# A change to a kernel

A Trainium2 kernel in raw Bass for eight cores. Each change is traced through the code before it is run; then its result is given, and at the end why.

## The inputs

From the reference program:

~~~python
kernel_name = 'mk_decoder_postln_d2_seqx_r8_70b428'
~~~

The reference program's inputs, by name, type and shape, before any split over the cores:

~~~text
x: float32 [8, 256, 128]
ctx_1024: float32 [8, 512, 128]
L0_attn_Wq: float32 [128, 128]
L0_attn_bq: float32 [128]
L0_attn_Wk: float32 [128, 128]
L0_attn_bk: float32 [128]
L0_attn_Wv: float32 [128, 128]
L0_attn_bv: float32 [128]
L0_attn_Wo: float32 [128, 128]
L0_attn_norm_w: float32 [8]
L0_xattn_Wq: float32 [128, 128]
L0_xattn_bq: float32 [128]
L0_xattn_Wk: float32 [128, 128]
L0_xattn_bk: float32 [128]
L0_xattn_Wv: float32 [128, 128]
L0_xattn_bv: float32 [128]
L0_xattn_Wo: float32 [128, 128]
L0_xattn_bo: float32 [128]
L0_ffn_w1: float32 [512, 128]
L0_ffn_conv_w: float32 [512, 1, 3]
L0_ffn_conv_b: float32 [512]
L0_ffn_w2: float32 [128, 512]
L1_attn_wq: float32 [128, 128]
L1_attn_wk: float32 [128, 128]
L1_attn_wv: float32 [128, 128]
L1_attn_wgq: float32 [128, 64]
L1_attn_wgk: float32 [128, 64]
L1_attn_wgv: float32 [128, 64]
L1_attn_r_out_w: float32 [64, 128]
L1_attn_gate_local_w: float32 [16, 8]
L1_attn_gate_remote_w: float32 [16, 8]
L1_attn_w_out: float32 [128, 128]
L1_xattn_ln_g: float32 [128]
L1_xattn_ln_b: float32 [128]
L1_xattn_cln_g: float32 [128]
L1_xattn_cln_b: float32 [128]
L1_xattn_Wq: float32 [128, 1024]
L1_xattn_Wkv: float32 [128, 128]
L1_xattn_Wo: float32 [1024, 128]
L1_xattn_Wff1: float32 [128, 1024]
L1_xattn_Wff2: float32 [512, 128]
L1_ffn_up: float32 [8, 256, 128]
L1_ffn_gate: float32 [8, 256, 128]
L1_ffn_down: float32 [8, 128, 256]
L1_ffn_router: float32 [8, 128]
L1_ffn_w_up_s: float32 [256, 128]
L1_ffn_w_gate_s: float32 [256, 128]
L1_ffn_w_down_s: float32 [128, 256]
~~~

## The kernel

This version passes the check below. Parts that the changes do not touch are left out, as marked.

~~~python
from contextlib import ExitStack
import numpy as np
import concourse.bass as bass
from concourse import mybir
F32 = mybir.dt.float32
F16 = mybir.dt.float16
BF16 = mybir.dt.bfloat16
ALU = mybir.AluOpType
ACT = mybir.ActivationFunctionType
AX = mybir.AxisListType
NCORES, S, D, SC = 8, 256, 128, 512
P = 128
NT = S // P
NK = SC // P
# ... lines 15 to 22 left out
XH, XD = 16, 64
NP = XH // 2
FFC = HID // P
NE, EH = 8, 256
# ... lines 27 to 34 left out
LAYER = sum(UNITS)
LATENT_BANK = (7, 0)
RING = 6
LAG = (3, 3, 2, 2, 2, 5)
CAUSAL_LAG = (1, 2)
PER_GROUP = (1, 2)
def unit(L, t, i):
    g, kt = (i, 0) if t == 0 else (i // 2, i % 2 if L < 2 else 1 - i % 2)
    return LAYER * L + UNITS[0] * t + i, g, kt, WIN if (L, t, kt) == (2, 1, 0) else P
ON_POOL = (10, 170)
def on_pool(t, i):
# ... lines 46 to 52 stand in the diff
        if on_diagonal(t_, i_):
            causal_made[on_pool(t_, i_)] += 1
            CAUSAL_COUNT[t_, i_] = causal_made[on_pool(t_, i_)]
HEAD_STEP = HG * ROWS + DH
# ... lines 57 to 63 stand in the diff
AT_10 = (0, 1, 2, 3, 4, 4, 5, 5)
AT_11 = (0, 3, 2, 8, 0, 1, 3, 3, 9)
def units_before(L, t):
    return LAYER * L + UNITS[0] * t
def groups_before(L, t):
    return NG * (NT * (L - 1) + t)
def tile(t):
    return slice(t * P, t * P + P)
def spans(columns):
    at, n = {}, 0
    for name, width in columns:
# ... lines 75 to 77 left out
W_LOADS = (
    [("qkv0", 384), ("o0", 128)],
    [("k1", 128), ("v1", 128), ("q1", 128), ("o1", 128), ("cols", 6)],
    [("q2", 128), ("k2", 128), ("v2", 128), ("gq", 64), ("gk", 64), ("gv", 64), ("rout", 128), ("o2", 128)],
    [("xk", 128), ("xv", 64), ("xq", XH * XD), ("xo", XH * XD), ("ff1", 2 * HID), ("ff2", HID)],
    [("router", NE), ("ugs", 2 * EH), ("downs", 2 * D), ("ug", NE * 2 * EH), ("down", 2 * NE * D)],
# ... lines 84 to 89 left out
C_COLS = [("cos", NT * DH), ("sin", NT * DH), ("head", HG), ("one", 1),
          ("latm", NLH), ("idx", NE), ("tri", P)]
C_AT, C_ALL = spans(C_COLS)
def decoder_program(nc, x, ctx, w, w12, rows, convrows, cst, out):
    with ExitStack() as st:
# ... lines 95 to 100 left out
        sig = Signals()
# ... lines 102 to 111 left out
        area = [sb(f"AREA{n}", [P, width]) for n, width in enumerate((4096, 4096, 3072, 3072, 2048))]
# ... lines 113 to 124 left out
        W2Q = sb("W2Q", [P, HID // P, D], BF16)
        TERN = view(0, 5 * HID, [2, HID])
        wsum = sb("wsum", [P, 2])
# ... lines 128 to 131 left out
        ones = sb("ones", [P, P])
# ... lines 133 to 138 left out
        GPROD = sb("GPROD", [P, 2, D])
        def weight(name):
            a, b = W_AT[name]
            return W[:, a:b]
# ... lines 143 to 151 left out
        XIN = sb("XIN", [P, NT, D])
        CTX = sb("CTX", [P, NK, D])
        CN = sb("CN", [P, NK, D])
        X = sb("X", [P, NT, D])
        Y = sb("Y", [P, NT, D])
        XN = sb("XN", [P, NT, D])
        XT = sb("XT", [P, S])
        ZT = sb("ZT", [P, S])
        XNT = sb("XNT", [P, S])
# ... lines 161 to 163 left out
        QK = view(1, 0 * 512, [NT, 2 * D])
        QR = view(1, 1 * 512, [NT, 2 * D])
        SQ = view(1, 2 * 512, [NT, 2 * D])
        QS = view(2, 0, [NT, 2 * D])
        ROT = view(1, 3 * 512, [NT, 2 * D])
# ... lines 169 to 177 left out
        V0 = sb("V0", [P, NT, D])
# ... lines 179 to 203 left out
        VX = sb("VX", [P, NK, XD])
        QHI = view(1, 0, [NP, 2 * S], F16)
        QX = view(1, 2048, [NP, 2 * S], F16)
        NMW = sb("NMW", [P, NP, 4], F16)
        PX = view(0, 0, [2, NK, 512])
        XS = VP[1][:].rearrange("p t n -> p (t n)")[:, 0:1024].rearrange("p (b n) -> p b n", b=2)
        ONE16 = sb("ONE16", [P, 2, XD], F16)
        XR = V0[:].rearrange("p t n -> p (t n)")
        OT = view(2, 0, [NP, S])
        FTH = view(3, 2048, [FFC, S])
        FF = view(2, 2048, [FFC, S])
        OHB = sb("OHB", [P, NT, NE], BF16)
        XM = view(3, 0, [NE, S])
# ... lines 217 to 220 left out
        HME = view(0, 0, [2, NE, S])
        warm_up = sb("warm_up", [P, 1])
        LN_LIFT = sb("LN_LIFT", [P, 1])
        RNDS = sb("RNDS", [P, 2])
        SM = sb("SM", [P, 512])
        PS = st.enter_context(nc.psum_tensor("PS", [P, 8, 512], F32))
        def bank(k, lo=0, n=512):
            return PS[:, k, lo:lo + n]
        def sm(a, n):
            return SM[:, a:a + n]
        STATS, MV, VAR, VAR2, RSTD, RSTD2 = 0, 36, 48, 54, 486, 492
        SSUM, RMS2, QMAX = 64, 128, 416
        AMAX, INV, SCALE, DESCALE = 192, 194, 196, 198
# ... lines 234 to 239 stand in the diff
        FF_BANK = (0, 0, 2, 0)
        QUERIES, KEYS_ = range(2)
        KEY_QUERY, QUERY_KEY0, QUERY_KEY1 = range(3)
        def q_bank(c):
            return 5 if c == 1 else 0
        def value_bank(c):
            return 1 if c == NP - 1 else 5
        def sum_bank(c):
            return 3 if c == NP - 1 else value_bank(c)
        def halves(a, part):
# ... lines 250 to 252 left out
        def _(sp):
# ... lines 254 to 270 left out
            for t in range(NT):
                sp.wait_ge(sig["out"], t + 1)
                sp.dma_start(out[:, t, :], X[:, t, :]).then_inc(sig["stored"], 16)
            sp.wait_ge(sig["stored"], 16 * NT)
        @block.tensor
        def _(pe):
# ... lines 277 to 279 left out
            def single(name):
                done_once[0] += 1
                assert SINGLE_PS[name] == done_once[0]
                return sig["single_ps"], 1
            def nothing():
                pass
            def transpose_tiles(src, k, name, ready, counts):
                for t in range(NT):
                    pe.wait_ge(sig[ready], counts[t])
                    ins = tr(bank(k, t * P, P), src[:, t, :], ident[:])
                ins.then_inc(sig[name], 1)
# ... lines 291 to 299 left out
            def keep_warm(place, k=None):
                n = scored[0]
                if FILL.get(place) and k is None and n >= 2:
                    pe.wait_ge(sig["p"], n - 1)
                for _ in range(FILL.get(place, 0)):
                    mm(bank(4 + n % 2 if k is None else k, 0, P), identb[:], identb[:], start=True, stop=True)
# ... lines 306 to 373 left out
            def square_scales():
# ... lines 375 to 378 left out
                ins.then_inc(*single("rmsT"))
# ... lines 380 to 386 left out
            def attention(L, t, side=(), at=()):
                lag, weighed = LAG[2 * L + t], 0
                for i in range(UNITS[t] + lag):
                    keep_warm((L, t, i))
# ... lines 391 to 400 left out
            def out_project(L, t):
                o, w_ = bank(t, P, P), weight(("o0", "o1", "o2")[L])
# ... lines 403 to 410 left out
            def x_transpose(t, ready, n):
                transpose_tile(X, t, "xT_ps", ready, t + 1)
            def queries1(t):
                pe.wait_ge(sig["xT"], 2 + t + 1)
                mm(bank(t, P, P), weight("q1"), XT[:, tile(t)], start=True, stop=True).then_inc(sig["qc_ps"], 1)
# ... lines 416 to 424 left out
            def to_ffn(t):
                return [nothing, lambda: out_project(1, t), lambda: transpose_tile(Y, t, "xsT_ps", "xs", t + 1)]
# ... lines 427 to 436 left out
            keep_warm("start")
# ... lines 438 to 441 left out
            for t in range(NT):
                keep_warm(("qkv", t))
                pe.wait_ge(sig["xT"], t + 1)
                mm(bank(2 + t, 0, 384), XT[:, tile(t)], weight("qkv0"), start=True, stop=True).then_inc(sig["qkv_ps"], 1)
            transpose_tiles(CTX, 6, "cT_ps", "ctx_in", (16, 16))
            def stacks(t):
                keep_warm(("stacks", t))
                pe.wait_ge(sig["ident"], 2)
                pe.wait_ge(sig["qe" if t == 0 else "qe_pool"], 1)
                for n, e in enumerate((QE, KE)):
# ... lines 452 to 454 left out
            def keys1():
# ... lines 456 to 458 left out
                mm(bank(2, 0, S), weight("k1"), CTXT[:], start=True, stop=True).then_inc(*single("kc"))
            def key_stack(t):
                pe.wait_ge(sig["kc"], 1)
# ... lines 462 to 464 left out
            def values1():
                pe.wait_ge(sig["qkT"], 4)
                for t in range(NT):
                    ins = mm(bank(1, t * P, P), CTXT[:, tile(t)], weight("v1"), start=True, stop=True)
                ins.then_inc(*single("v1"))
            def weight_sums():
                pe.wait_ge(sig["wabs"], 1)
                pe.wait_ge(sig["v1"], 1)
                mm(bank(1, 0, 2), ones[:], wsum[:], start=True, stop=True).then_inc(*single("wsum"))
# ... lines 474 to 483 left out
            keep_warm(("ffn", 1))
# ... lines 485 to 489 left out
            for k in range(NK):
                ins = tr(bank(6, k * P, P), CN[:, k, :], ident[:])
            ins.then_inc(*single("cnT"))
# ... lines 493 to 496 left out
                ins.then_inc(sig["hT_ps"], 1)
            keep_warm(("ffn", 2))
            turn_hidden(0)
            pe.wait_ge(sig["cnT"], 1)
            pe.wait_ge(sig["w_in3"], 16)
            mm(bank(7), weight("xk"), CNT[:], start=True, stop=True).then_inc(*single("xk"))
            turn_hidden(1)
            pe.wait_ge(sig["w2q"], 1)
            for t in range(NT):
                pe.wait_ge(sig["hT"], t + 1)
                for c in range(FFC):
                    ins = mm(bank(t, 0, P), HT[:, t, c * P:c * P + P], W2Q[:, c, :], start=c == 0, stop=c == FFC - 1)
                ins.then_inc(sig["f_ps"], 1)
# ... lines 510 to 515 stand in the diff
                mm(bank(t, P, P), weight("q2"), XT[:, tile(t)], start=True, stop=True)
                mm(bank(t, 2 * P, P), weight("k2"), XT[:, tile(t)], start=True, stop=True).then_inc(sig["qc_ps"], 1)
            def query_stack2(t):
                pe.wait_ge(sig["qc"], 2 + t + 1)
                stack(t, QUERIES, t).then_inc(sig["q_ps"], 1)
            def key_stack2(t):
                pe.wait_ge(sig["qc"], 2 + t + 1)
                pe.wait_ge(*((sig["ks2"], 1) if t else (sig["xkv"], 1)))
                stack(6, KEYS_, t).then_inc(sig["k_ps"], 1)
            def values2(t):
                pe.wait_ge(sig["wg"], 1)
                pe.wait_ge(sig["q"], 2 + t + 1)
                mm(bank(t, 0, P), XT[:, tile(t)], weight("v2"), start=True, stop=True)
                for a in range(2):
                    ins = mm(bank(t, P + a * P, P), WGT[:, a, :], XT[:, tile(t)], start=True, stop=True)
                ins.then_inc(sig["v2_ps"], 1)
            def latent_stacks():
                pe.wait_ge(sig["xp"], 1)
                pe.wait_ge(sig["xkl"], 1)
                mm(PS[0:64, 7, 0:S], weight("gq"), XT[:], start=True, stop=True)
                mm(PS[0:64, 7, S:S + NL], weight("gk"), XP[:, 0:NL], start=True, stop=True)
                mm(PS[:, 7, S + NL:S + 2 * NL], XP[:], weight("gv"), start=True, stop=True).then_inc(*single("g"))
# ... lines 538 to 557 left out
            def latent_out():
                pe.wait_ge(sig["remT"], NT)
                mm(bank(LATENT_BANK[1], 0, S), weight("rout")[0:64, :], REMT[:], start=True, stop=True).then_inc(sig["rem2_ps"], 1)
# ... lines 561 to 563 left out
            keep_warm(("window", 0))
# ... lines 565 to 630 left out
            def first_wide_q(t):
                pe.wait_ge(sig["xnT"], t + 1)
                mm(bank(FIRST_Q_BANK[t], t * P, P), weight("xq")[:, 0:P], XNT[:, tile(t)], start=True, stop=True).then_inc(sig["xq0_ps"], 1)
            def wide_q(c):
                if c > 1:
                    pe.wait_ge(sig["ql"], 1 if c == 2 else c)
                mm(bank(q_bank(c), 0, S), weight("xq")[:, c * P:c * P + P], XNT[:], start=True, stop=True).then_inc(sig["xq_ps"], 1)
# ... lines 638 to 648 left out
            def wide_max_pair(c, m):
# ... lines 650 to 652 left out
                for k, keys in enumerate((KHL, KHX)):
                    rows_ = slice(XD * k, XD * k + XD)
# ... lines 655 to 661 left out
            def wide_scores(c, kt):
                n = NK * c + kt
# ... lines 664 to 671 left out
            def wide_weigh(c):
                pe.wait_ge(sig["px"], NK * c + NK)
                if 0 < c < NP - 1:
                    pe.wait_ge(sig["oT"], c)
                for kt in range(NK):
                    for h in range(2):
                        ins = mm(PS[h * XD:(h + 1) * XD, value_bank(c), 0:S], VX[:, kt, :], PX[:, c % 2, kt, h * S:h * S + S],
                                 start=kt == 0, stop=kt == NK - 1, skip_group_check=True)
                ins.then_inc(sig["pvx_ps"], 1)
            def wide_sums(c):
                pe.wait_ge(sig["xsum"], c + 1)
                for part, one in enumerate((ONE16[:, 0].bitcast(BF16), ONE16[:, 1])):
                    for h in range(2):
                        ins = mm(PS[h * XD:(h + 1) * XD, sum_bank(c), S:2 * S], one, halves(XS[:, c % 2], part)[:, h * S:h * S + S],
                                 start=part == 0, stop=part == 1, skip_group_check=True)
                ins.then_inc(sig["den_ps"], 1)
            def wide_out(c):
                pe.wait_ge(sig["oT"], c + 1)
                for t in range(NT):
                    mm(bank(7, t * P, P), OT[:, c, t * P:t * P + P], weight("xo")[:, c * P:c * P + P],
                       start=c == 0 and t == 0, stop=False, skip_group_check=True)
            def wide_ff(i):
                if i == 0:
                    pe.wait_ge(sig["ql"], NP)
                elif i == 2:
                    pe.wait_ge(sig["xmax"], 4 * NP)
# ... lines 698 to 700 left out
                mm(bank(o, 0, S), weight("ff1")[:, i * P:i * P + P], XNT[:], start=True, stop=True)
                mm(bank(o, S, S), weight("ff1")[:, HID + i * P:HID + i * P + P], XNT[:], start=True, stop=True).then_inc(sig["ff_ps"], 1)
            def wide_ff_out(i):
                pe.wait_ge(sig["ff"], i + 1)
                for t in range(NT):
                    ins = mm(bank(7, t * P, P), FF[:, i, t * P:t * P + P], weight("ff2")[:, i * P:i * P + P],
# ... lines 707 to 710 left out
            for n, step in enumerate(to_wide(1)):
                keep_warm(("to_wide", n))
# ... lines 713 to 715 left out
            keep_warm("wide")
# ... lines 717 to 721 left out
            for c in range(NP):
# ... lines 723 to 725 left out
                if c + 1 < NP:
# ... lines 727 to 730 left out
                if c + 2 < NP:
                    wide_q(c + 2)
                else:
                    wide_ff(c + 2 - NP)
                wide_scores(c, 2)
                wide_scores(c, 3)
                if c + 1 < NP:
# ... lines 738 to 744 left out
                if c + 1 < NP:
                    wide_row(c + 1)
                if c >= 2:
                    wide_out(c - 2)
            wide_ff(3)
            wide_sums(NP - 1)
            wide_weigh(NP - 1)
            wide_ff_out(0)
            wide_ff_out(1)
            wide_out(NP - 2)
            wide_ff_out(2)
# ... lines 756 to 779 stand in the diff
                        if i == 0 and part == 0 and e % 2 == 0:
                            pe.wait_ge(sig["xm"], e // 2 + 1)
                        ins = mm(bank(i, part * S, S), weight("ug")[:, e * 512 + c * P:e * 512 + c * P + P], XM[:, e, :],
                                 start=e == 0, stop=e == NE - 1)
                    if i == 0 and part == 0:
                        shared_up(3).then_inc(*single("us"))
                ins.then_inc(sig["ug_ps"], 1)
                if i == 0:
                    pe.wait_ge(sig["hs"], 1)
                    for t in range(NT):
                        for c in range(2):
                            mm(bank(2 + t, 0, P), HS[:, c, t * P:t * P + P], weight("downs")[:, c * D:c * D + D],
                               start=c == 0, stop=False, skip_group_check=True)
            keep_warm("hidden5", 0)
            for c in range(2):
                for t in range(NT):
                    for e in range(NE):
                        pe.wait_ge(sig["hme"], c * NE // 2 + e // 2 + 1)
                        ins = mm(bank(2 + t, 0, P), HME[:, c, e, tile(t)], weight("down")[:, (c * NE + e) * D:(c * NE + e + 1) * D],
                                 start=False, stop=c == 1 and e == NE - 1, skip_group_check=True)
# ... lines 800 to 802 left out
        def _(act):
            f = nc.scalar.activation
            did = Steps("act_step")
            def nothing():
                pass
            def copy_xT(n, t=None):
                act.wait_ge(sig["xT_ps"], n)
                if t is None:
                    f(XT[:], bank(0, 0, S), ACT.Copy).then_inc(*did("xT"))
                else:
                    f(XT[:, tile(t)], bank(t, 0, P), ACT.Copy).then_inc(*did("xT"))
# ... lines 814 to 829 left out
            def copy_queries(k, n, t):
                act.wait_ge(sig["q_ps"], n)
                f(QT[:, :, tile(t)], bank(k).rearrange("p (g n) -> p g n", g=NG), ACT.Copy).then_inc(*did("q"))
# ... lines 833 to 835 left out
            def copy_xsT(t):
                act.wait_ge(sig["xsT_ps"], t + 1)
                f(XST[:, 1 + t * P:1 + t * P + P], bank(t, 0, P), ACT.Copy).then_inc(*did("xsT"))
# ... lines 839 to 844 left out
            def high_queries(t):
                act.wait_ge(sig["roped" if t == 0 else "roped_pool"], 1)
                for n, (e, parts) in enumerate(((KE, slice(0, 2)), (QE, slice(0, 3, 2)))):
                    f(e[:, t].rearrange("p h (a e) -> p h a e", e=DH)[:, :, parts, :],
                      QR[:, t, (1 - n) * D:(2 - n) * D].rearrange("p (h e) -> p h e", e=DH).unsqueeze(2).to_broadcast([P, NH, 2, DH]),
                      ACT.Copy).then_inc(*did("qkhi"))
# ... lines 851 to 853 left out
            def stacks(t):
                act.wait_ge(sig["qkT_ps"], t + 1)
                for n, dst in ((1, K0), (0, Q0)):
                    f(dst[:, :, tile(t)], bank(t).bitcast(F16)[:, n * 512:n * 512 + 512].rearrange("p (g n) -> p g n", g=NG),
                      ACT.Copy).then_inc(*did("qkT"))
            def high_keys():
                act.wait_ge(sig["single_ps"], SINGLE_PS["kc"])
# ... lines 861 to 864 left out
            def square_scales():
                act.wait_ge(sig["single_ps"], SINGLE_PS["rmsT"])
                f(RMST[:], bank(0, 0, S), ACT.Copy).then_inc(*did("rmsT"))
            high_queries(0)
            act.wait_ge(sig["cT_ps"], 1)
            f(CTXT[:], bank(6, 0, S), ACT.Copy).then_inc(*did("cT"))
# ... lines 871 to 881 left out
                f(TH[:, t], bank(2 + t), ACT.Tanh, scale=0.5).then_inc(*did("th"))
            act.wait_ge(sig["hscale"], 1)
            f(U[:, 0, :], U[:, 0, :], ACT.Identity, scale=sm(SCALE, 1), bias=RNDS[:, 0:1]).then_inc(*did("rounded"))
            act.wait_ge(sig["rounded"], 1)
            f(HQ[:, 0, :], U[:, 0, :], ACT.Identity, bias=RNDS[:, 1:2]).then_inc(*did("hq_act"))
            act.wait_ge(sig["single_ps"], SINGLE_PS["cnT"])
            f(CNT[:], bank(6), ACT.Identity, scale=column(2), bias=column(3)).then_inc(*did("cnT"))
            for t in range(NT):
                act.wait_ge(sig["hT_ps"], t + 1)
                f(HT[:, t, :], bank(4 + t).bitcast(BF16)[:, 0:512], ACT.Copy).then_inc(*did("hT"))
            act.wait_ge(sig["single_ps"], SINGLE_PS["xk"])
# ... lines 893 to 899 stand in the diff
            def gates2(t):
                act.wait_ge(sig["v2"], t + 1)
                f(GATE[:, :, tile(t)], bank(t, P, 2 * P).rearrange("p (a n) -> p a n", a=2), ACT.Tanh, scale=0.5).then_inc(*did("gate"))
            def second_keys():
                act.wait_ge(sig["k_ps"], 4)
                f(KS[:, :, tile(1)], bank(6).rearrange("p (g n) -> p g n", g=NG), ACT.Identity, bias=const("one")).then_inc(*did("ks2_act"))
            def second_key_stacks():
                act.wait_ge(sig["ks2_act"], 1)
                for j in range(HG):
                    f(K4[0][:, j, :, tile(1)], KS[:, :, tile(1)], ACT.Identity, scale=const("head")[:, j:j + 1]).then_inc(
# ... lines 910 to 913 left out
            def latent_copy(t):
                act.wait_ge(sig["lpT_ps"], t + 1)
                f(LPT[:, t], bank(LATENT_BANK[t]), ACT.Copy).then_inc(*did("lpT"))
            def latent_back(t):
                act.wait_ge(sig["remT_ps"], t + 1)
                f(REMT[:, tile(t)], PS[0:64, LATENT_BANK[t], 0:P], ACT.Copy).then_inc(*did("remT"))
            def normed(t):
                act.wait_ge(sig["xnT_ps"], t + 1)
                f(XNT[:, tile(t)], bank(t, 0, P), ACT.Identity, scale=column(0), bias=column(1)).then_inc(*did("xnT"))
            def to_wide(t):
                return [nothing, nothing, lambda: normed(t)]
            def latent_queries():
                act.wait_ge(sig["latkv"], 1)
                f(GQT[:], PS[0:64, 7, 0:S], ACT.Copy).then_inc(*did("gqT"))
# ... lines 928 to 957 left out
            def high_half(c, h, k, part, name):
                for to in range(2):
                    f(QHI[to * XD:(to + 1) * XD, c, h * S + part.start:h * S + part.stop], PS[h * XD:(h + 1) * XD, k, part], ACT.Copy).then_inc(
# ... lines 961 to 973 left out
            def wide_row(c):
                act.wait_ge(sig["row_ps"], c + 1)
                f(QX[0:1, c, :], PS[0:1, 6, :], ACT.Copy).then_inc(*did("row"))
            def wide_exp(c, kt):
                act.wait_ge(sig["sx_ps"], NK * c + kt + 1)
# ... lines 979 to 981 left out
                f(PX[:, c % 2, kt, :], bank(3 + (NK * c + kt) % 2), ACT.Exp, scale=float(XD) ** -0.5, bias=LN_LIFT[:]).then_inc(*did("px"))
# ... lines 983 to 986 left out
            wide_row(0)
            for c in range(NP):
                for kt in range(NK):
                    if kt == 2:
                        if c + 2 < NP:
                            wide_high(c + 2)
                        else:
                            wide_tanh(c + 2 - NP)
                    wide_exp(c, kt)
                if c + 1 < NP:
# ... lines 997 to 1002 stand in the diff
            for i in range(2):
                act.wait_ge(sig["ug_ps"], i + 1)
                f(THM[:, i, :], bank(i, S, S), ACT.Tanh, scale=0.5).then_inc(*did("thm"))
        @block.gpsimd
        def _(pool):
            g_ = nc.gpsimd
            did = Steps("pool_step")
            def settle():
                pool.wait_ge(*did.latest())
            for m in (ident, identb, ident16):
# ... lines 1013 to 1023 left out
            g_.memset(ones[:], 1.0).then_inc(*did("pool_set"))
            g_.memset(VP[0][:], 0.0).then_inc(*did("vp_set"))
            def inverse_root(width, b=0, again=False):
                pool.wait_ge(sig["var"], did.count.get("rstd", 0) + 1)
                if again:
                    g_.tensor_tensor(sm(RSTD2 + b, width), sm(VAR2 + b, width), powm[:, 0:width], ALU.pow).then_inc(*did("rstd2"))
                g_.tensor_tensor(sm(RSTD + b, width), sm(VAR + b, width), powm[:, 0:width], ALU.pow).then_inc(*did("rstd"))
# ... lines 1031 to 1081 left out
            def rotated():
# ... lines 1083 to 1091 left out
                g_.tensor_tensor(QR[:, 1], QR[:, 1], ROT[:, 1], ALU.add).then_inc(*did("roped_pool"))
                settle()
                qq, kk = (QR[:, 1, a * D:a * D + D].rearrange("p (h e) -> p h e", e=DH) for a in range(2))
# ... lines 1095 to 1103 left out
            def ternary(n):
                pool.wait_ge(sig["wcl"], 1)
                t = TERN[:, n, :]
                g_.tensor_scalar(t, RAW12[:, n * HID:(n + 1) * HID], wcl[:, 2 + n:3 + n], ROUND, ALU.mult, ALU.add).then_inc(*did())
                settle()
                g_.tensor_scalar(t, t, -ROUND, 1.0, ALU.add, ALU.min).then_inc(*did())
# ... lines 1110 to 1120 left out
            inverse_root(NK, CTX_BLOCK)
# ... lines 1122 to 1127 left out
            def wide_sums(c):
                if c >= 2:
                    pool.wait_ge(sig["den_ps"], c - 1)
                pool.wait_ge(sig["px"], NK * c + 2)
                g_.tensor_tensor(XS[:, c % 2], PX[:, c % 2, 0], PX[:, c % 2, 1], ALU.add).then_inc(*did())
                for kt in range(2, NK):
                    settle()
                    pool.wait_ge(sig["px"], NK * c + kt + 1)
                    g_.tensor_tensor(XS[:, c % 2], XS[:, c % 2], PX[:, c % 2, kt], ALU.add).then_inc(*did("xadd" if kt == NK - 1 else None))
                settle()
                g_.tensor_tensor(halves(XS[:, c % 2], 1), XS[:, c % 2], halves(XS[:, c % 2], 0), ALU.subtract).then_inc(*did("xsum"))
            for c in range(NP):
# ... lines 1140 to 1144 left out
        def _(dve):
            v = nc.vector
            did = Steps("dve_step")
            def settle():
                dve.wait_ge(*did.latest())
            def norm_stats(src, tiles, block=0, again=False):
                for t in tiles:
                    v.bn_stats(sm(STATS + 6 * (block + t), 6), src[:, t, :]).then_inc(*did())
                settle()
                v.memset(sm(PAD, 1), 0.0)
                for t in tiles:
                    v.bn_aggr(sm(MV + 2 * (block + t), 2), sm(STATS + 6 * (block + t), 6)).then_inc(*did())
                settle()
                b, n = block + tiles[0], len(tiles)
                var = sm(MV + 2 * b, 2 * n).rearrange("p (t a) -> p t a", a=2)[:, :, 1]
                if again:
                    v.tensor_scalar(sm(VAR2 + b, n), var, 1.0 + EPS, EPS * EPS, ALU.mult, ALU.add).then_inc(*did())
                v.tensor_scalar(sm(VAR + b, n), var, EPS, None, ALU.add).then_inc(*did("var"))
                return did.count["var"]
            def norm_apply(dst, src, tiles, n, name, root=None):
                dve.wait_ge(sig["rstd" if root is None else "rstd2"], n)
                for t in tiles:
                    v.tensor_scalar(dst[:, t, :], src[:, t, :], sm(MV + 2 * t, 1), sm((RSTD if root is None else root) + t, 1), ALU.subtract, ALU.mult).then_inc(*did(name))
                settle()
            norms = {}
            def residual(L, t):
                dve.wait_ge(sig["o_ps"], 2 * L + t + 1)
                ps = bank(t, P, P)
                if L == 0:
                    v.scalar_tensor_tensor(out=Y[:, t, :], in0=XIN[:, t, :], scalar=2.0, in1=ps, op0=ALU.mult, op1=ALU.add).then_inc(*did())
                else:
                    v.tensor_tensor(Y[:, t, :], ps, X[:, t, :], ALU.add).then_inc(*did())
                settle()
                norms[L, t] = norm_stats(Y, (t,), again=L == 2)
            def head_stacks(L, t, src):
                for j in range(HG):
                    v.tensor_scalar(K4[L % 2][:, j, :, tile(t)], src[:, :, tile(t)], const("head")[:, j:j + 1], None, ALU.mult).then_inc(
# ... lines 1182 to 1203 left out
            def max_unit(L, t, u):
# ... lines 1205 to 1208 left out
                v.tensor_reduce(rows_, bank(2 + m % 2, 0, nh * nk).rearrange("p (j n) -> p j n", j=nh), AX.X, ALU.max,
# ... lines 1210 to 1213 left out
            def shift(L, t, g):
                dve.wait_ge(sig["nmT_ps"], groups_before(L, t) + g + 1)
                q = QT[:, g, tile(t)]
                v.tensor_tensor(q, q, bank(t).bitcast(F16)[:, 0:P], ALU.add).then_inc(*did("qs"))
# ... lines 1218 to 1243 left out
            def scaled(t):
                dve.wait_ge(sig["qkv_ps"], t + 1)
                v.tensor_tensor(QK[:, t], bank(2 + t, 0, 2 * D), row("b0")[:, 0:2 * D], ALU.add).then_inc(*did("qk"))
                settle()
                qmax, inv = sm(QMAX + 32 * t, 32), sm(RMS2 + 32 * t, 32)
                heads = QK[:, t].rearrange("p (a e) -> p a e", e=DH)
                v.tensor_reduce(qmax, heads, AX.X, ALU.max, apply_absolute_value=True).then_inc(*did())
# ... lines 1251 to 1258 left out
            def raw_values(t):
                v.tensor_tensor(V0[:, t], bank(2 + t, 2 * D, D), row("b0")[:, 2 * D:3 * D], ALU.add).then_inc(*did("qkv_used"))
            def rotated():
# ... lines 1262 to 1269 left out
                v.tensor_tensor(QR[:, 0], QR[:, 0], ROT[:, 0], ALU.add).then_inc(*did("roped"))
                settle()
                qq, kk = (QR[:, 0, a * D:a * D + D].rearrange("p (h e) -> p h e", e=DH) for a in range(2))
# ... lines 1273 to 1279 left out
            def squared_norms():
                dve.wait_ge(sig["sq"], NT)
                v.tensor_reduce(sm(SSUM, 64), SQ[:].rearrange("p t (a e) -> p (t a) e", e=DH), AX.X, ALU.add).then_inc(*did())
                v.tensor_tensor(sm(QMAX, 64), sm(QMAX, 64), sm(QMAX, 64), ALU.mult).then_inc(*did())
                settle()
                v.tensor_scalar(sm(SSUM, 64), sm(SSUM, 64), 1.0 / DH, RMS_EPS, ALU.mult, ALU.add).then_inc(*did())
                settle()
                v.reciprocal(sm(SSUM, 64), sm(SSUM, 64)).then_inc(*did())
                settle()
                v.scalar_tensor_tensor(out=sm(RMS2, 64), in0=sm(SSUM, 64), scalar=1.0 / LIFT, in1=sm(QMAX, 64), op0=ALU.mult,
                                       op1=ALU.mult).then_inc(*did())
                settle()
            def first_values():
                dve.wait_ge(sig["vp_set"], 1)
                for t in range(NT):
                    rk = sm(RMS2 + 32 * t + NH, NH).rearrange("p (g j) -> p g j", j=HG)
                    v.tensor_tensor(value_places(0, t), by_head(V0[:, t]),
                                    rk.unsqueeze(3).to_broadcast([P, NG, HG, DH]), ALU.mult).then_inc(*did("v0" if t else None))
                for t in range(NT):
                    v.tensor_copy(RMSQ[:, t, :].rearrange("p (j g e) -> p j g e", j=HG, e=DH),
                                  sm(RMS2 + 32 * t, NH).rearrange("p (g j) -> p j g", j=HG).unsqueeze(3).to_broadcast([P, HG, NG, DH])).then_inc(
                                      *did("rms" if t else None))
            def low_keys():
                dve.wait_ge(sig["kc_hi"], 1)
                v.scalar_tensor_tensor(out=HL[:, 1, KEYS_, :], in0=bank(2, 0, S), scalar=column(4), in1=HL[:, 0, KEYS_, :],
                                       op0=ALU.add, op1=ALU.subtract).then_inc(*did("kc"))
            def raw_values1():
                dve.wait_ge(sig["single_ps"], SINGLE_PS["v1"])
                dve.wait_ge(sig["rows_in1"], 16)
                dve.wait_ge(sig["vp_set"], 2)
                for t in range(NT):
                    v.tensor_tensor(value_places(1, t), by_head(bank(1, t * P, P)), by_head(row("bv1")), ALU.add).then_inc(*did("v1" if t else None))
            def weight_sums():
                dve.wait_ge(sig["w12_in"], 16)
                for n in range(2):
                    v.tensor_reduce(wsum[:, n:n + 1], RAW12[:, n * HID:(n + 1) * HID], AX.X, ALU.add,
                                    apply_absolute_value=True).then_inc(*did("wabs" if n else None))
            def weight_scales():
                dve.wait_ge(sig["single_ps"], SINGLE_PS["wsum"])
                v.tensor_scalar(wcl[:, 0:2], bank(1, 0, 2), 1.0 / (D * HID), 1e-5, ALU.mult, ALU.max).then_inc(*did())
# ... lines 1320 to 1322 left out
            def first_out(t):
                weighed(0, t)
                dve.wait_ge(sig["rmsT"], 1)
                v.tensor_tensor(ZT[:, tile(t)], bank(6 + t, 0, P), RMST[:, tile(t)], ALU.mult).then_inc(*did("zT"))
            def low_queries1(t):
                dve.wait_ge(sig["qc_hi"], t + 1)
                v.scalar_tensor_tensor(out=HL[:, 1, QUERIES, tile(t)], in0=bank(t, P, P), scalar=column(5), in1=HL[:, 0, QUERIES, tile(t)],
                                       op0=ALU.add, op1=ALU.subtract).then_inc(*did("qc"))
            def to_second(t):
                return [lambda: first_out(t), lambda: residual(0, t), lambda: norm_apply(X, Y, (t,), norms[0, t], "x1"),
                        lambda: low_queries1(t), nothing]
            def second_stacks():
                dve.wait_ge(sig["ks"], 2)
                for j in range(HG):
                    v.tensor_scalar(K4[1][:, j], KS[:], const("head")[:, j:j + 1], None, ALU.mult).then_inc(*did("k4_1" if j == HG - 1 else None))
# ... lines 1338 to 1350 left out
            def scales(t, back, name=None):
                col = [sm(c + t, 1) for c in (AMAX, INV, SCALE)]
# ... lines 1353 to 1357 left out
            def quantised(t):
                v.tensor_scalar(X[:, t, :], Y[:, t, :], sm(MV + 2 * t, 1), None, ALU.subtract).then_inc(*did())
                settle()
                v.tensor_reduce(sm(AMAX + t, 1), X[:, t, :], AX.X, ALU.max, apply_absolute_value=True).then_inc(*did())
                dve.wait_ge(sig["rstd"], norms[1, t])
                settle()
                v.tensor_scalar(sm(AMAX + t, 1), sm(AMAX + t, 1), sm(RSTD + t, 1), 1e-5, ALU.mult, ALU.max).then_inc(*did())
                v.tensor_scalar(X[:, t, :], X[:, t, :], sm(RSTD + t, 1), None, ALU.mult).then_inc(*did())
                settle()
                scales(t, lambda: v.tensor_scalar(sm(DESCALE + t, 1), sm(AMAX + t, 1), 1.0 / 127.0, None, ALU.mult).then_inc(*did()))
                v.tensor_scalar(Y[:, t, :], X[:, t, :], sm(SCALE + t, 1), ROUND, ALU.mult, ALU.add).then_inc(*did())
                settle()
                v.tensor_scalar(Y[:, t, :], Y[:, t, :], -ROUND, sm(DESCALE + t, 1), ALU.add, ALU.mult).then_inc(*did("xs"))
# ... lines 1371 to 1373 left out
            def context_stats():
                norms["context"] = norm_stats(CTX, range(NK), CTX_BLOCK)
# ... lines 1376 to 1378 left out
            dve.wait_ge(sig["rstd"], norms["context"])
            for t in range(NK):
                b = CTX_BLOCK + t
                v.tensor_scalar(CN[:, t, :], CTX[:, t, :], sm(MV + 2 * b, 1), sm(RSTD + b, 1), ALU.subtract, ALU.mult).then_inc(
                    *did("cn" if t == NK - 1 else None))
            dve.wait_ge(sig["w_in2"], 16)
            v.tensor_tensor(GPROD[:], weight("q2").unsqueeze(1).to_broadcast([P, 2, D]), row("gates").rearrange("p (a n) -> p a n", a=2),
                            ALU.mult).then_inc(*did())
            settle()
            v.tensor_reduce(WG[:], GPROD[:].rearrange("p a (h e) -> p (a h) e", e=DH), AX.X, ALU.add).then_inc(*did())
# ... lines 1389 to 1393 left out
            for t in range(NT):
                dve.wait_ge(sig["th"], t + 1)
                v.scalar_tensor_tensor(out=U[:, t, :], in0=TH[:, t, :], scalar=1.0, in1=bank(2 + t), op0=ALU.add, op1=ALU.mult).then_inc(*did())
                settle()
                v.tensor_reduce(sm(AMAX + t, 1), U[:, t, :], AX.X, ALU.max, apply_absolute_value=True).then_inc(*did())
                settle()
                v.tensor_scalar(sm(AMAX + t, 1), sm(AMAX + t, 1), 2e-5, None, ALU.max).then_inc(*did())
                settle()
                scales(t, lambda: v.tensor_scalar(sm(DESCALE + t, 1), sm(AMAX + t, 1), 0.5 / 127.0, wcl[:, 1:2], ALU.mult,
# ... lines 1403 to 1405 left out
                v.tensor_scalar(U[:, t, :], U[:, t, :], sm(SCALE + t, 1), ROUND, ALU.mult, ALU.add).then_inc(*did())
                settle()
                v.tensor_scalar(HQ[:, t, :], U[:, t, :], -ROUND, None, ALU.add).then_inc(*did("hq"))
# ... lines 1409 to 1412 left out
            for t in range(NT):
                dve.wait_ge(sig["f_ps"], t + 1)
                v.scalar_tensor_tensor(out=Y[:, t, :], in0=bank(t, 0, P), scalar=sm(DESCALE + t, 1), in1=X[:, t, :],
                                       op0=ALU.mult, op1=ALU.add).then_inc(*did())
                settle()
                norms[3, t] = norm_stats(Y, (t,))
            def chunk_sums(t):
                dve.wait_ge(sig["xT"], 4 + t + 1)
                a = slice(t * NL // 2, (t + 1) * NL // 2)
                v.tensor_reduce(XP[:, a], XT[:, tile(t)].rearrange("p (n a) -> p n a", a=LCH), AX.X, ALU.add).then_inc(*did())
# ... lines 1423 to 1429 left out
            def keys2(t):
                dve.wait_ge(sig["k_ps"], 2 + t + 1)
                v.tensor_scalar(KS[:, :, tile(t)], bank(6).rearrange("p (g n) -> p g n", g=NG), const("one"), None, ALU.add).then_inc(*did("ks2"))
# ... lines 1433 to 1436 left out
            def latent_stacks():
                dve.wait_ge(sig["single_ps"], SINGLE_PS["g"])
# ... lines 1439 to 1445 left out
            def latent_max(t):
                dve.wait_ge(sig["ls_ps"], t + 1)
                v.tensor_reduce(sm(LMAX + 8 * t, 8), bank(LATENT_BANK[t]).rearrange("p (h n) -> p h n", n=NL), AX.X, ALU.max).then_inc(*did())
            def latent_less(t):
                settle()
                v.tensor_tensor(LP[:, t].rearrange("p (h n) -> p h n", n=NL), bank(LATENT_BANK[t]).rearrange("p (h n) -> p h n", n=NL),
                                sm(LMAX + 8 * t, 8).unsqueeze(2).to_broadcast([P, NLH, NL]), ALU.subtract).then_inc(*did("ls"))
            def latent_norm(t):
                dve.wait_ge(sig["rem_ps"], t + 1)
                rsrc = bank(LATENT_BANK[t], 0, 72).rearrange("p (a e) -> p a e", e=9)
                rec = sm(LREC + 8 * t, 8)
# ... lines 1457 to 1460 left out
            def gates():
                dve.wait_ge(sig["gate"], NT)
                v.tensor_scalar(GATE[:], GATE[:], 1.0, 0.5, ALU.add, ALU.mult).then_inc(*did())
# ... lines 1464 to 1472 left out
            def second_norm(t):
                norm_apply(XN, Y, (t,), t + 1, "xn", RSTD2)
            def to_wide(t):
                return [lambda: third_out(t), lambda: residual(2, t), lambda: second_norm(t)]
            norm_apply(X, Y, (0,), norms[3, 0], "x3")
            wide_keys()
            norm_apply(X, Y, (1,), norms[3, 1], "x3")
# ... lines 1480 to 1519 left out
            def first_wide_high(t):
                dve.wait_ge(sig["xq0_ps"], t + 1)
                for to in range(2):
                    v.tensor_copy(QHI[to * XD:(to + 1) * XD, 0, S + t * P:S + t * P + P], PS[XD:P, FIRST_Q_BANK[t], tile(t)]).then_inc(
                        *did("qb" if to else None))
                settle()
            def low_halves(c, k, part, name):
                for h in range(2):
                    a = slice(h * S + part.start, h * S + part.stop)
                    v.tensor_tensor(QX[64:128, c, a], PS[h * XD:(h + 1) * XD, k, part], QHI[h * XD:(h + 1) * XD, c, a], ALU.subtract).then_inc(
                        *did(name if h else None))
            def first_wide_low(t):
                dve.wait_ge(sig["qh" if t else "qh0"], 1)
                low_halves(0, FIRST_Q_BANK[t], tile(t), "ql" if t else None)
            def wide_low(c):
                dve.wait_ge(sig["qh"], c + 1)
                low_halves(c, q_bank(c), slice(0, S), "ql")
            def wide_max(c, m):
# ... lines 1538 to 1543 stand in the diff
                    settle()
                v.reciprocal(XR, bank(sum_bank(c), S, S)).then_inc(*did())
                settle()
                dve.wait_ge(sig["pvx_ps"], c + 1)
                v.tensor_tensor(OT[:, c, :], bank(value_bank(c), 0, S), XR, ALU.mult).then_inc(*did("oT"))
            def wide_ff(i):
                dve.wait_ge(sig["fth"], i + 1)
                v.scalar_tensor_tensor(out=FTH[:, i, :], in0=FTH[:, i, :], scalar=1.0, in1=bank(FF_BANK[i], S, S), op0=ALU.add, op1=ALU.mult).then_inc(*did())
                settle()
                v.scalar_tensor_tensor(out=FF[:, i, :], in0=FTH[:, i, :], scalar=0.5, in1=bank(FF_BANK[i], 0, S), op0=ALU.mult, op1=ALU.mult).then_inc(*did("ff"))
            steps = to_wide(1)
# ... lines 1555 to 1562 left out
            wide_max(0, FIRST_MAXIMA[3])
            first_wide_low(0)
            first_wide_low(1)
            wide_low(1)
            for c in range(NP):
                if c >= 2:
                    wide_norm(c - 2)
                if c + 1 < NP:
                    for m in range(4):
                        wide_max(c + 1, m)
                if c + 2 < NP:
# ... lines 1574 to 1579 stand in the diff
            wide_ff(2)
            wide_norm(NP - 2)
# ... lines 1582 to 1590 stand in the diff
            eq = sm(ONEHOT, 16).rearrange("p (t e) -> p t e", t=NT)
            idx = const("idx").unsqueeze(1).to_broadcast([P, NT, NE])
# ... lines 1593 to 1599 stand in the diff
            settle()
# ... lines 1601 to 1606 stand in the diff
            ths = THS[:].rearrange("p c n -> p (c n)")
            v.scalar_tensor_tensor(out=ths, in0=ths, scalar=1.0, in1=bank(3), op0=ALU.add, op1=ALU.mult).then_inc(*did())
            settle()
            v.scalar_tensor_tensor(out=HS[:].rearrange("p c n -> p (c n)"), in0=ths, scalar=0.5, in1=bank(2), op0=ALU.mult, op1=ALU.mult).then_inc(*did("hs"))
            for i in range(2):
                dve.wait_ge(sig["thm"], i + 1)
                v.scalar_tensor_tensor(out=THM[:, i, :], in0=THM[:, i, :], scalar=1.0, in1=bank(i, S, S), op0=ALU.add, op1=ALU.mult).then_inc(*did())
                settle()
                v.scalar_tensor_tensor(out=HM[:, i, :], in0=THM[:, i, :], scalar=0.5, in1=bank(i, 0, S), op0=ALU.mult, op1=ALU.mult).then_inc(*did())
                settle()
                for e in range(0, NE, 2):
# ... lines 1618 to 1620 left out
            for t in range(NT):
                dve.wait_ge(sig["d_ps"], t + 1)
                v.tensor_tensor(Y[:, t, :], bank(2 + t, 0, P), X[:, t, :], ALU.add).then_inc(*did())
                settle()
                last[t] = norm_stats(Y, (t,))
                if t:
                    norm_apply(X, Y, (0,), last[0], "out")
            norm_apply(X, Y, (1,), last[1], "out")
def kernel(**inputs):
# ... lines 1630 to 1636 left out
    def by_row_tile(a):
        return a.reshape(NG, HG, DH, -1).transpose(1, 0, 2, 3).reshape(D, -1)
    wkv = g["L1_xattn_Wkv"]
    up, gate, down = g["L1_ffn_up"], g["L1_ffn_gate"], g["L1_ffn_down"]
    pieces = dict(
        qkv0=cat(g["L0_attn_Wq"].T, g["L0_attn_Wk"].T, g["L0_attn_Wv"].T), o0=by_row_tile(g["L0_attn_Wo"].T),
        k1=g["L0_xattn_Wk"].T, v1=g["L0_xattn_Wv"].T, q1=g["L0_xattn_Wq"].T, o1=by_row_tile(g["L0_xattn_Wo"].T),
# ... lines 1644 to 1648 left out
        xk=cat(wkv[:, 0:XD], wkv[:, 0:XD]), xv=wkv[:, XD:], xq=g["L1_xattn_Wq"],
        xo=chunks(g["L1_xattn_Wo"]), ff1=g["L1_xattn_Wff1"], ff2=chunks(g["L1_xattn_Wff2"]),
        router=g["L1_ffn_router"].T, ugs=cat(g["L1_ffn_w_up_s"].T, g["L1_ffn_w_gate_s"].T), downs=chunks(g["L1_ffn_w_down_s"].T),
        ug=np.concatenate([up, gate], axis=1).transpose(2, 0, 1).reshape(D, NE * 2 * EH),
        down=down.transpose(2, 0, 1).reshape(2, P, NE * D).transpose(1, 0, 2).reshape(P, 2 * NE * D),
# ... lines 1654 to 1666 left out
    constants = dict(
        cos=chunks(cos), sin=chunks(sin), head=p[:, None] // ROWS == np.arange(HG)[None, :],
        one=p[:, None] % ROWS == ONE_ROW,
        latm=(p[:, None] // DH == np.arange(NLH)[None, :]) / LCH, idx=np.broadcast_to(np.arange(NE) - NE, (P, NE)),
# ... lines 1671 to 1679 left out
    xs = np.ascontiguousarray(g["x"].reshape(NCORES, NT, P, D).transpose(0, 2, 1, 3))
    ctxs = np.ascontiguousarray(g["ctx_1024"].reshape(NCORES, NK, P, D).transpose(0, 2, 1, 3))
    per_core = [dict(x=xs[n], ctx=ctxs[n], **arrays) for n in range(NCORES)]
    nc = bacc.Bacc("TRN2", target_bir_lowering=False, num_devices=1)
    ins = {k: nc.dram_tensor(f"in_{k}", a.shape, mybir.dt.from_np(a.dtype), kind="ExternalInput").ap() for k, a in per_core[0].items()}
    o = nc.dram_tensor("out_x", (P, NT, D), F32, kind="ExternalOutput").ap()
# ... lines 1686 to 1688 left out
    return np.ascontiguousarray(y.transpose(0, 2, 1, 3)).reshape(NCORES, S, D)
~~~

## The check

Each version is built for the chip and then run in the instruction-level simulator with its race detector on. The run must end, and the outputs must be finite and agree with the reference within bounds. A version can fail by a data race, a semaphore race, a deadlock, NaN or inf, wrong values, a read of memory that it has not written, or a refusal by the build. The simulator fills memory that was never written with NaN and refuses most reads of bytes that still belong to an earlier tile.

## Change 1, to the kernel above

~~~diff
--- before.py
+++ after.py
@@ -46,7 +46,7 @@
     return ON_POOL[t] >> i & 1 == 1
 def on_diagonal(t, i):
     return t == 0 or i % 2 == 1
-SINGLE_PS = {name: n + 1 for n, name in enumerate(("kc", "rmsT", "v1", "wsum", "cnT", "xk", "xv", "g", "rt", "us"))}
+SINGLE_PS = {name: n + 1 for n, name in enumerate(("kc", "rmsT", "v1", "wsum", "cnT", "xk", "xv", "rc", "g", "rt", "us"))}
 CAUSAL_COUNT, causal_made = {}, [0, 0]
 for t_ in range(2):
     for i_ in range(UNITS[t_]):
@@ -57,7 +57,7 @@
 FILL = {
     'start': 10, ('qkv', 1): 1, ('stacks', 0): 28, ('stacks', 1): 1, (0, 0, 0): 49, (0, 0, 1): 8, (0, 0, 5): 8,
     ('ffn', 1): 18, ('ffn', 2): 24, ('window', 0): 8, ('to_wide', 0): 8, ('to_wide', 1): 4, ('to_wide', 2): 34,
-    'norm': 34,
+    'sum5': 8, 'logits': 8, 'norm': 16,
 }
 AT_00 = (0, 2, 3, 4)
 AT_01 = (2, 2, 5, 5, 6, 6, 7, 1, 1, 2, 3, 4, 8, 8, 10)
@@ -234,6 +234,7 @@
         LMAX, LREC = 232, 248
         XREC, LOGMAX, ONEHOT, FIRST = 336, 344, 352, 368
         PAD = 400
+        RSUM, RCENT = 200, 208
         CTX_BLOCK = NT
         FIRST_MAXIMA = (0, 2, 1, 3)
         FIRST_Q_BANK = (0, 7)
@@ -510,6 +511,8 @@
             for k in range(NK):
                 ins = mm(bank(6, k * XD, XD), CNT[:, k * P:k * P + P], weight("xv"), start=True, stop=True)
             ins.then_inc(*single("xv"))
+            pe.wait_ge(sig["w_in4"], 16)
+            mm(bank(6, NK * XD, NE), ones[:], weight("router"), start=True, stop=True).then_inc(*single("rc"))
             def queries_keys2(t):
                 pe.wait_ge(sig["xT"], 4 + t + 1)
                 pe.wait_ge(sig["w_in2"], 16)
@@ -756,24 +759,27 @@
             wide_out(NP - 1)
             wide_ff_out(3)
             pe.wait_ge(sig["px"], NP * NK)
+            keep_warm("sum5", 4)
+            transpose_tiles(Y, 5, "yT_ps", "y5", (1, 1))
+            keep_warm("logits", 4)
+            pe.wait_ge(sig["yT"], 1)
+            pe.wait_ge(sig["rcent"], 1)
+            for t in range(NT):
+                ins = mm(bank(1, t * NE, NE), XNT[:, t * P:t * P + P], sm(RCENT, NE), start=True, stop=True)
+            ins.then_inc(*single("rt"))
             keep_warm("norm", 4)
             transpose_tiles(X, 0, "xT_ps", "x5", (1, 2))
-            pe.wait_ge(sig["xT"], 7)
-            pe.wait_ge(sig["w_in4"], 16)
-            for t in range(NT):
-                ins = mm(bank(1, t * NE, NE), XT[:, t * P:t * P + P], weight("router"), start=True, stop=True)
-            ins.then_inc(*single("rt"))
             def shared_up(c):
                 return mm(bank(2 + c // 2, (c % 2) * S, S), weight("ugs")[:, c * P:c * P + P], XT[:], start=True, stop=True)
-            for c in range(3):
-                shared_up(c)
-            keep_warm("chosen", 4)
             pe.wait_ge(sig["oh"], 1)
             for e in range(NE):
                 for t in range(NT):
                     ins = mm(bank(4 + e // 2, (e % 2) * S + t * P, P), OHB[:, t, e:e + 1].to_broadcast([P, P]), identb[:], start=True, stop=True)
                 if e % 2:
                     ins.then_inc(sig["mb_ps"], 1)
+            pe.wait_ge(sig["xT"], 7)
+            for c in range(3):
+                shared_up(c)
             for i in range(2):
                 for part, c in enumerate((i, 2 + i)):
                     for e in range(NE):
@@ -893,7 +899,9 @@
             f(KHL[0:64, :], PS[0:64, 7, :], ACT.Copy).then_inc(*did())
             f(KHX[64:128, :], PS[64:128, 7, :], ACT.Copy).then_inc(*did("khi"))
             act.wait_ge(sig["single_ps"], SINGLE_PS["xv"])
-            f(VX[:], bank(6, 0, NK * XD).rearrange("p (k d) -> p k d", k=NK), ACT.Copy).then_inc(*did("xkv"))
+            f(VX[:], bank(6, 0, NK * XD).rearrange("p (k d) -> p k d", k=NK), ACT.Copy).then_inc(*did())
+            act.wait_ge(sig["single_ps"], SINGLE_PS["rc"])
+            f(sm(RSUM, NE), bank(6, NK * XD, NE), ACT.Copy).then_inc(*did("xkv"))
             def high_parts2(t):
                 act.wait_ge(sig["qc_ps"], 2 + t + 1)
                 f(HL[:, 0, :, tile(t)], bank(t, P, 2 * P).rearrange("p (a n) -> p a n", a=2), ACT.Copy).then_inc(*did("qc_hi"))
@@ -997,6 +1005,8 @@
                     wide_row(c + 1)
             wide_tanh(2)
             wide_tanh(3)
+            act.wait_ge(sig["yT_ps"], 1)
+            f(XNT[:], bank(5, 0, S), ACT.Copy).then_inc(*did("yT"))
             copy_xT(7)
             act.wait_ge(sig["single_ps"], SINGLE_PS["us"])
             f(THS[:].rearrange("p c n -> p (c n)"), bank(3), ACT.Tanh, scale=0.5).then_inc(*did("ths"))
@@ -1538,6 +1548,10 @@
                 n = 4 * c + (m if c else FIRST_MAXIMA.index(m))
                 dve.wait_ge(sig["xmx_ps"], n + 1)
                 v.tensor_reduce(NMW[:, c, m:m + 1], bank(1 + n % 2 if n else 3), AX.X, ALU.max, negate=True).then_inc(*did("xmax"))
+            def centred_router():
+                dve.wait_ge(sig["xkv"], 1)
+                v.scalar_tensor_tensor(out=sm(RCENT, NE), in0=sm(RSUM, NE), scalar=-1.0 / D, in1=weight("router"), op0=ALU.mult,
+                                       op1=ALU.add).then_inc(*did("rcent"))
             def wide_norm(c):
                 dve.wait_ge(sig["den_ps"], c + 1)
                 if c == NP - 1:
@@ -1574,6 +1588,8 @@
                     wide_low(c + 2)
                 else:
                     wide_ff(c + 2 - NP)
+                if c == NP - 1:
+                    centred_router()
                 if c == 0:
                     for t in range(NT):
                         norm_apply(X, Y, (t,), norms[2, t], "x4")
@@ -1582,9 +1598,9 @@
             wide_norm(NP - 1)
             wide_ff(3)
             dve.wait_ge(sig["y_ps"], 1)
-            v.tensor_tensor(Y[:], bank(7, 0, S).rearrange("p (t n) -> p t n", t=NT), X[:], ALU.add).then_inc(*did())
+            v.tensor_tensor(Y[:], bank(7, 0, S).rearrange("p (t n) -> p t n", t=NT), X[:], ALU.add).then_inc(*did("y5"))
             settle()
-            norm_apply(X, Y, range(NT), norm_stats(Y, range(NT)), "x5")
+            norms["head"] = norm_stats(Y, range(NT))
             dve.wait_ge(sig["single_ps"], SINGLE_PS["rt"])
             lg = bank(1, 0, NT * NE).rearrange("p (t e) -> p t e", t=NT)
             mx, first = sm(LOGMAX, 2), sm(FIRST, 2)
@@ -1593,7 +1609,7 @@
             v.tensor_reduce(mx, lg, AX.X, ALU.max).then_inc(*did())
             settle()
             v.tensor_tensor(eq, lg, mx.unsqueeze(2).to_broadcast([P, NT, NE]), ALU.is_equal).then_inc(*did())
-            settle()
+            norm_apply(X, Y, range(NT), norms["head"], "x5")
             v.tensor_tensor(eq, eq, idx, ALU.mult).then_inc(*did())
             settle()
             v.tensor_reduce(first, eq, AX.X, ALU.min).then_inc(*did())
@@ -1601,6 +1617,8 @@
             v.tensor_tensor(OHB[:], idx, first.unsqueeze(2).to_broadcast([P, NT, NE]), ALU.is_equal).then_inc(*did("oh"))
             for e in range(0, NE, 2):
                 dve.wait_ge(sig["mb_ps"], e // 2 + 1)
+                if e == 0:
+                    dve.wait_ge(sig["xT"], 7)
                 v.tensor_tensor(XM[:, e:e + 2, :], XT[:].unsqueeze(1).to_broadcast([P, 2, S]), bank(4 + e // 2).rearrange("p (e n) -> p e n", n=S),
                                 ALU.mult).then_inc(*did("xm"))
             dve.wait_ge(sig["ths"], 1)
~~~

### Trace

1. The diff, hunk by hunk:
- `SINGLE_PS` gains "rc" between "xv" and "g", so "rc" = 8, "g" = 9, "rt" = 10, "us" = 11.
- `FILL` gains 'sum5' and 'logits', and 'norm' falls to 16.
- `RSUM, RCENT = 200, 208` are new places in `SM`.
- PE: a new matmul into bank 6, columns 256 to 263, behind `w_in4`.
- PE tail: Y is transposed into bank 5, logits come from `XNT` and `RCENT` into bank 1, X is transposed later, and `shared_up` moves after `oh`.
- ACT: the VX copy loses the name "xkv", and the RSUM copy takes it.
- ACT tail: bank 5 is copied to `XNT` as "yT".
- DVE: `centred_router`, its call at c = 7, the name "y5", the delayed `norm_apply`, and a new `xT` wait before XM.

2. The algebra. `ones` as the stationary operand gives every partition the column sum of the router. `RCENT` is then router − sum/128. The product of raw Y with RCENT equals (Y − mean)·router, which is the old logit divided by the positive factor rstd of that token. Only `is_equal` against the maximum uses the logits, so the chosen expert is unchanged apart from rounding near ties. No systematic value fault appears.

3. `SM` places. AMAX to DESCALE end at 199, RSUM is 200 to 207, RCENT is 208 to 215, and LMAX starts at 232. RMS2 covers 128 to 191. The printed places do not overlap.

4. Single counts. PE runs xv (7) and then rc (8) immediately. "g" follows later in `latent_stacks`, and then "rt" and "us". `assert SINGLE_PS[name] == done_once[0]` therefore holds for the printed order.

5. Does RCENT read data that is ready? The DVE waits for `xkv`, which ACT raises after the RSUM copy. That copy waited for "rc", and PE issued rc after `pe.wait_ge(sig["w_in4"], 16)`. Router bytes and RSUM are both covered. All three operands are SBUF tensors starting at partition 0. The DMA that raises `w_in4` is in left-out lines. No printed line makes it depend on this PE point.

6. Bank 6, PE against ACT. PE issues:
`ins = mm(bank(6, k * XD, XD), ...)` for k = 0..3, filling columns 0 to 255, then `ins.then_inc(*single("xv"))`. Next come `pe.wait_ge(sig["w_in4"], 16)` and `mm(bank(6, NK * XD, NE), ones[:], ...)` at columns 256 to 263.
ACT issues `act.wait_ge(sig["single_ps"], SINGLE_PS["xv"])`, that is ≥ 7, then `f(VX[:], bank(6, 0, NK * XD)...)`. Only after that copy does it wait for "rc".
Is there an edge from the VX read to the rc write? PE's only wait between them is `w_in4`, which concerns weight data. Is there an edge the other way? ACT's wait of 7 is met by xv alone. Neither access is ordered with the other.

7. Do disjoint columns save it? 1 KiB and 32 bytes at offset 1024 both lie inside the 2 KiB of bank 6, on all 128 partitions, hence all four quadrants. The Trainium skill's PSUM page states that a TensorE write and a ScalarE read of one bank × quadrant collide, even at disjoint columns, and that the hardware does not arbitrate. It asks for a semaphore guard by bank × quadrant rather than by address.

8. Could the neighbours always keep them apart in time? If `w_in4` has arrived, PE issues rc directly behind xv while ACT starts the 256-column read on the same increment. If ACT is still copying KHL and KHX, its read comes later and may miss rc. If the weights arrive late, rc may come after the read. These are timings, not ordering edges. The accumulate bits cause no additional harm: rc's start clears bits, not xv data.

9. Does the printed code treat such sharing as a hazard? `sum_bank(c)` returns 3 while `value_bank(c)` returns 1 for c = 7, where `wide_sums(NP - 1)` precedes `wide_weigh(NP - 1)`. One bank would have let the DVE read sums while PE wrote values. `FIRST_Q_BANK = (0, 7)` likewise splits two column-disjoint tiles over two banks. The new line has no such separation. The finding stands: an unordered PSUM bank conflict.

10. The later reuse of bank 6. `stack(6, KEYS_, 0)` waits for `xkv` ≥ 1, now raised after both ACT copies, so that write follows the reads. VX's own increment is an anonymous step on the same in-order engine, ahead of the named one.

11. Tail, bank 5 and XNT. `transpose_tiles(Y, 5, "yT_ps", "y5", (1, 1))` waits for y5 = 1, which one DVE add raises. DVE has by then passed `wide_norm(6)`, the last printed reader of bank 5. The XNT overwrite follows `yT_ps`, which follows y5, which follows `y_ps`, behind the last wide FF matmuls that read XNT. This closes.

12. Tail, bank 1 and the waits. Logits go to bank 1 after `yT`; `wide_norm(7)` read it before y5. DVE waits for "rt" before `norm_apply`, and "rt" needs only y5, yT and rcent. X's transpose needs x5 = 2, made after the logits maximum; `oh` needs no X transpose. PE then waits for `xT` 7, which ACT produces after `yT`. No cycle forms.

13. Tail, moved matmuls. The mask matmuls write banks 4 to 7. Bank 5 was last read by ACT for `yT`, already awaited; bank 7 by the y5 add. XM's new `dve.wait_ge(sig["xT"], 7)` orders its XT read. The `ug` matmuls into bank 0 follow PE's `xT` wait, so ACT's read of that bank is done. Bank 1 is rewritten at i = 1, after PE has waited for `xm`, which follows the logits reads.

14. DVE settling. `eq` is written before `norm_apply`, whose final `settle()` waits on the latest DVE step before `eq` is multiplied. The body of `Steps` is left out, so this is not used as a fault.

15. Ranking. The tail is consistently ordered. The one fault found is the missing edge between ACT's VX read and PE's rc write in bank 6, and it is met well before the tail. The absence of ordering holds on every schedule, while actual overlap depends on when `w_in4` lands and how far ACT has got. The forecast is a data race reported as a bank conflict, with some chance that a detector looking only at overlapping bytes or actual times lets it through.

Verdict before the run: it fails with a data race (chance of passing: 22 in 100).

### Result

The version failed with a data race.

~~~text
PsumBankConflict: PSUM bank conflict (core 0): Activation READ(PS) and the earlier PE WRITE(PS) both use PSUM bank 6, partitions 0-31, and nothing orders them: the earlier instruction is PE instruction #533 and engine Activation is only synchronized with PE instructions through #532.
Prior Instruction I-800 :  PE Matmult wait:S[w_in4]>=16 out=[dt.float32@PS_set+3328:[[4096, 128], [1, 8]]] in=[dt.float32@W_set+5638:[[12558, 128], [1, 8]], dt.float32@ones_set:[[128, 128], [1, 128]]] start_tensor_calc=True stop_tensor_calc=True tile_size=(128, 128) tile_position=(0, 0)  update:S[single_ps]++1
Current Instruction I-1950 : ACT Activation wait:S[single_ps]>=7 out=[dt.float32@VX_set:[[256, 128], [1, 256]]] in=[dt.float32@PS_set+3072:[[4096, 128], [1, 256]], 0, 1, 0] func=ActivationFunctionType.Copy  update:S[act_step]++1
~~~

## Trying a fix

Step 6 found this fault. I-800 is the "rc" matmul (PS+3328, columns 256 to 263); I-1950 is the VX copy, waiting for single_ps>=7. PE #533 lies beyond ordered #532. The copy must wait for count 8, avoiding a PE wait on ACT.

~~~diff
--- before.py
+++ after.py
@@ -899,7 +899,6 @@
             f(KHL[0:64, :], PS[0:64, 7, :], ACT.Copy).then_inc(*did())
             f(KHX[64:128, :], PS[64:128, 7, :], ACT.Copy).then_inc(*did("khi"))
-            act.wait_ge(sig["single_ps"], SINGLE_PS["xv"])
+            act.wait_ge(sig["single_ps"], SINGLE_PS["rc"])
             f(VX[:], bank(6, 0, NK * XD).rearrange("p (k d) -> p k d", k=NK), ACT.Copy).then_inc(*did())
-            act.wait_ge(sig["single_ps"], SINGLE_PS["rc"])
             f(sm(RSUM, NE), bank(6, NK * XD, NE), ACT.Copy).then_inc(*did("xkv"))
             def high_parts2(t):
~~~

Both ACT reads of bank 6 now follow "rc", and the next printed PE write there waits for xkv. Count 8 also covers xv, since PE raises both in order. No cycle is added among printed lines, because rc needs only w_in4. The remaining risk is a second fault that the first one hid, in the reordered tail or in left-out readers of the moved values; the printed banks and waits there look closed. Chance of passing: 85 in 100.

The patched version passed the check.

The patched version passed, as forecast, though it was not run on a chip. The run bears out that the new wait closes the bank 6 conflict and that no second fault lay hidden where the check looks. The patch cures the fault and keeps the whole change. It gives up the freedom of the `VX` copy to run before the weights behind `w_in4` have landed and "rc" is done. No other printed place needs mending.

## Why change 1 failed

The deciding rule is on the PSUM page of the Trainium skill: two engines are kept apart by bank × quadrant, not by address, so disjoint columns do not excuse a missing order.

Before the change the `VX` copy raised "xkv" itself, and the next printed PE write of bank 6, `stack(6, KEYS_, t)` for t = 0, waits for it.

A chip would be exposed too: that page measures a collision error and wrong data when such a write and read overlap in time; that overlap was not run here.

The trace in hindsight. The forecast was right, by the real cause. Step 6 decided it, and step 7 supplied the rule that disjoint columns do not help. Step 10, on the next write of bank 6 after `xkv`, and the tail traced in steps 11 to 13 carry over unchanged to the patched version, whose run reported nothing there. The open doubt of step 15, whether the detector looks only at overlapping bytes or actual times, is settled: it reports the bank and the missing order. Steps 5 and 14 touched left-out lines and based no fault on them.

To carry over. When a matmul is added to a PSUM bank that another engine reads in the same 32-partition quadrant, check that the waits order the new write before the read or after it, even where the columns are disjoint.
